# A change to a kernel

A Trainium2 kernel in raw Bass. Each change is traced through the code before it is run; then its result is given, and at the end why.

## The inputs

From the reference program:

~~~python
kernel_name = 'mk_decoder_preln_d1_seqx_r8_2ab441'
~~~

The reference program's inputs, by name, type and shape:

~~~text
x: float32 [4, 256, 128]
ctx_1024: float32 [4, 256, 128]
L0_attn_W_qkv: float32 [3072, 128]
L0_attn_b_qkv: float32 [3072]
L0_attn_W_o: float32 [128, 1024]
L0_attn_b_o: float32 [128]
L0_xattn_Wq: float32 [128, 128]
L0_xattn_bq: float32 [128]
L0_xattn_Wk: float32 [128, 128]
L0_xattn_bk: float32 [128]
L0_xattn_Wv: float32 [128, 128]
L0_xattn_bv: float32 [128]
L0_xattn_Wo: float32 [128, 128]
L0_xattn_bo: float32 [128]
L0_ffn_Wr: float32 [128, 8]
L0_ffn_br: float32 [8]
L0_ffn_W1: float32 [8, 128, 512]
L0_ffn_b1: float32 [8, 512]
L0_ffn_W2: float32 [8, 512, 128]
L0_ffn_b2: float32 [8, 128]
~~~

## The kernel

This version passes the check below. Parts that the changes do not touch are left out, as marked.

~~~python
from contextlib import ExitStack
import concourse.bass as bass
from concourse import mybir
F32 = mybir.dt.float32
F32R = mybir.dt.float32r
BF16 = mybir.dt.bfloat16
U32 = mybir.dt.uint32
ALU = mybir.AluOpType
ACT = mybir.ActivationFunctionType
AX = mybir.AxisListType.X
P = 128
B, S, D = 4, 256, 128
NT = B * S // P
TPB = S // P
H, E1 = 16, 64
HP = H // 2
DH = 8
NE, HID = 8, 512
NC = HID // P
EPS_LN, EPS_RMS = 1e-5, 1.1920929e-07
MASKED = -1.0e38
WARM_UP = 13
PARTS_Q = (0, 0, 0, 1, 1, 2)
PARTS_K = (0, 1, 2, 0, 1, 0)
MAX_ROW = DH * len(PARTS_Q)
LAST = D - 1
LOW = 32
LAST_HALF = NE // 2
DT, ST = TPB, NT - TPB
PAIRS = 2 * ST * P
CAP = 256
SPARE = PAIRS // (CAP + 1)
NS = NE + SPARE
ROW = D + 4
ORDER = tuple(range(NE // 2)) + tuple(j for i in range(SPARE) for j in ((NE + i, NE // 2 + i) if i < NE // 2 else (NE + i,)))
# ... lines 36 to 42 stand in the diff
    if value > 0:
        eng.wait_ge(sem, value)
def decoder_layer(nc, x, ctx_in, w_qkv, b_qkv, w_o, b_o, wq, bq, wk, bk, wv, bv, wo, bo,
                  wr, br, w1, b1, w2, b2, out):
    ctx = ExitStack()
    with ctx:
        def sb(name, shape, dt=F32):
            return ctx.enter_context(nc.sbuf_tensor(name, shape, dt))
        def sem(name):
            return ctx.enter_context(nc.semaphore(name))
        resid = sb("resid", [P, NT, D])
        def overlay(*layouts):
            made = []
            for n, layout in enumerate(layouts):
                kept = ctx if n == len(layouts) - 1 else ExitStack()
                made += [kept.enter_context(nc.sbuf_tensor(name, [P, cols], dt)) for name, cols, dt in layout]
                if kept is not ctx:
                    kept.close()
            return made
        w_in, q_mem0, hid_hi, hid_lo = overlay([("w_in", 4096, F32)], [("q_mem0", 8192, BF16)],
                                               [("hid_hi", 2048, F32R), ("hid_lo", 2048, F32R)])
        w_nat = w_in[:, 0:3072].rearrange("p (hh c d) -> p hh c d", c=3, d=D)
        wv_c = w_in[:, 3072:4096].rearrange("p (hh d) -> p hh d", d=D)
        wk_mem, g_hi, ctxT, k_f, ovw, q_mem1 = overlay(
            [("wk_blk", 2048, F32), ("g_hi", 2048, F32R)], [("ctxT", 1024, F32), ("k_f", 1024, F32)],
            [("ovw", 4096, F32R)], [("q_mem1", 8192, BF16)])
        ovw = ovw[:, :].rearrange("p (r k n) -> p r k n", r=2, k=4)
        hid = [w[:, :].rearrange("p (c n) -> p c n", c=NC) for w in (hid_hi, hid_lo)]
        wk_blk = wk_mem[:, :].rearrange("p (hh n) -> p hh n", n=2 * D)
        q_mem = [q_mem0, q_mem1]
        q_st = [q_mem[b // 2][:, :].rearrange("p (r g n) -> p r g n", r=2, g=HP)[:, b % 2] for b in range(B)]
        px, w2_hi, g_lo, t_hi, t_lo = overlay(
            [("px", 4096, F32), ("w2_hi", 4096, F32R)],
            [("g_lo", 2048, F32R), ("t_hi", 3072, F32R), ("t_lo", 3072, F32R)])
        G = [w[:, :].rearrange("p (h n) -> p h n", n=D) for w in (g_hi, g_lo)]
        t_ring = [w[:, :].rearrange("p (h q) -> p h q", q=S) for w in (t_hi, t_lo)]
        yg = px[:, 0:PAIRS].rearrange("p (n d) -> p n d", d=D)
        px = px[:, :].rearrange("p (r n) -> p r n", r=2)
        wvT, v_sb, w1_hi = overlay([("wvT", 2048, F32R), ("v_sb", 2048, F32)], [("w1_hi", 4096, F32R)])
        wvT = wvT[:, :].rearrange("p (i n) -> p i n", i=2)
        v_sb = v_sb[:, :].rearrange("p (k n) -> p k n", k=2)
        p01, w1_lo, w2_lo, w1_raw, w2_raw = overlay(
            [("p01", H * S + H * P + HP * S, F32)], [("w1_lo", 4096, F32R), ("w2_lo", 4096, F32R)],
            [("w1_raw", 4096, F32), ("w2_raw", 4096, F32)])
        p0 = p01[:, 0:H * S].rearrange("p (h q) -> p h q", h=H)
        p1 = p01[:, H * S:H * S + H * P].rearrange("p (h q) -> p h q", h=H)
        zT = p01[:, H * S + H * P:].rearrange("p (c q) -> p c q", c=HP)
        wq_c = p01[:, 0:1024].rearrange("p (hh d) -> p hh d", d=D)
        wo_nat = p01[:, 6144:7168]
        ctx_nat = p01[:, 7168:8192].rearrange("p (t d) -> p t d", d=D)
        w1_p = [w[:, :].rearrange("p (e n) -> p e n", n=HID) for w in (w1_hi, w1_lo)]
        w2_p = [w[:, :].rearrange("p (n d) -> p n d", d=D) for w in (w2_hi, w2_lo)]
        w1_last = sb("w1_last", [P, LAST_HALF, HID])
        b_nat = sb("b_nat", [P, HP, 3])
        wgtT, yrow, woT = overlay([("wgtT", DT * P, F32R), ("yrow", 2 * CAP, F32)], [("woT", HP * D, F32)])
        yrow = yrow[:, :].rearrange("p (r n) -> p r n", r=2)
        woT = woT[:, :].rearrange("p (c d) -> p c d", d=D)
        n_parts, w1_late, nT, x_f = overlay([("n_parts", 2 * NT * P, F32R)], [("w1_late", LAST_HALF * HID, F32)], [("nT", NT * P, F32), ("x_f", 1024, F32)])
        last_halves = w1_last, w1_late[:, :].rearrange("p (e n) -> p e n", n=HID)
        n_parts = n_parts[:, :].rearrange("p (i n) -> p i n", i=2)
        x_f = x_f[:, :].rearrange("p (r n) -> p r n", r=2)
        negmax = sb("negmax", [P, 2, H])
        psums = sb("psums", [P, 2, H])
        rsum = sb("rsum", [P, 2, H])
        norm = sb("norm", [P, NT, D])
        stats = sb("stats", [P, NT, 6])
        mv = sb("mv", [P, 3, NT, 2])
        rstd = sb("rstd", [P, 3, NT])
        tmp8 = sb("tmp8", [P, 3, NT])
        negm = sb("negm", [P, 3, NT])
        x_hi, k_part = overlay([("x_hi", 1024, F32R)], [("k_part", 3 * NT * P, BF16)])
        k_part = k_part[:, :].rearrange("p (i n) -> p i n", i=3)
        xr, k_st = overlay([("xr", 2 * NS * ROW, F32)], [("k_st", HP * NT * P, BF16)])
        xr = xr[:, :].rearrange("p (n d) -> p n d", d=ROW)
        k_mem = k_st
        k_st = k_st[:, :].rearrange("p (g n) -> p g n", g=HP)
        v_pad = sb("v_pad", [P, NT, (DH + 1) * H + 32])
        v_heads = v_pad[:, :, 0:(DH + 1) * H].rearrange("p t (h d) -> p t h d", d=DH + 1)
        n2T = sb("n2T", [P, S])
        q_f, q_r, q_part, x_lo = overlay([("q_f", S, F32), ("q_r", S, F32), ("q_part", 3 * S, BF16)],
                                         [("x_lo", 1024, F32R)])
        q_part = q_part[:, :].rearrange("p (i n) -> p i n", i=3)
        x_p = [w[:, :].rearrange("p (r n) -> p r n", r=2) for w in (x_hi, x_lo)]
        mneg = sb("mneg", [P, TPB, H])
        m_rest = sb("m_rest", [P, TPB, H])
        m_split = sb("m_split", [P, TPB, 2, 3, HP], BF16)
        m_part = sb("m_part", [3 * H, S], BF16)
        o_raw = sb("o_raw", [P, 4, S])
        k_r = o_raw[:, :, :].rearrange("p a n -> p (a n)")
        yT, y_dense = o_raw[:, 0:2, :], o_raw[:, 2, :]
        r_den = sb("r_den", [P, TPB, 16])
        o_n = sb("o_n", [P, TPB, D])
        oT = sb("oT", [P, S])
        wx = sb("wx", [P, 4, D])
        wqk = sb("wqk", [P, 2, D])
        bqk = sb("bqk", [P, 2])
        brow = sb("brow", [P, 3, D])
        wr_sb = sb("wr_sb", [P, NE])
        wr_last = sb("wr_last", [P, NE])
        b2_sb = sb("b2_sb", [P, D])
        pick_f = sb("pick_f", [P, NE])
        pick = sb("pick", [P, NE, P], F32R)
        ident = sb("ident", [P, P])
        ident_b = sb("ident_b", [P, P], BF16)
        mask = sb("mask", [P, 4, P], BF16)
        half = sb("half", [P, NT])
        score = sb("score", [P, NT, NE])
        top = sb("top", [P, NT, 8])
        top_i = sb("top_i", [P, NT, 8], U32)
        top_f = sb("top_f", [P, NT, 2])
        iota8 = sb("iota8", [P, NE])
        gate = sb("gate", [P, 4, NT])
# ... lines 155 to 157 left out
        xrow = sb("xrow", [P, ST, 2, ROW])
        pad = sb("pad", [P, ROW])
# ... lines 160 to 163 left out
        hots = [sb(f"hot{g}", [P, 2 * (t1 - t0) + 1, NE], BF16) for g, (t0, t1) in enumerate(ROUTED[:2])]
# ... lines 165 to 181 left out
        b2col = sb("b2col", [P, NS])
        xs = nc.dram_tensor("xs", [NS * CAP, ROW], F32, kind="Internal").ap()
        ys = nc.dram_tensor("ys", [PAIRS, D], F32, kind="Internal").ap()
        ps = ctx.enter_context(nc.psum_tensor("ps", [P, 8, 512], F32))
# ... lines 186 to 203 left out
        s_mv2, s_n2, s_xb2 = sem("s_mv2"), sem("s_n2"), sem("s_xb2")
        s_misc, s_misc_ev = sem("s_misc"), sem("s_misc_ev")
        s_qpart, s_qfree = sem("s_qpart"), sem("s_qfree")
        s_qst = [sem(f"s_qst{b}") for b in range(B)]
        s_mst = [sem(f"s_mst{b}") for b in range(B)]
        s_mx, s_mx_ev, s_msplit = sem("s_mx"), sem("s_mx_ev"), sem("s_msplit")
        s_st, s_px, s_pv, s_pv_ev = sem("s_st"), sem("s_px"), sem("s_pv"), sem("s_pv_ev")
        s_mv3, s_n3 = sem("s_mv3"), sem("s_n3")
        s_wdiff, s_wr = sem("s_wdiff"), sem("s_wr")
        s_wlast = [sem(f"s_wlast{i}") for i in range(2)]
        s_whi, s_wlo, s_w2hi, s_w2lo = sem("s_whi"), sem("s_wlo"), sem("s_w2hi"), sem("s_w2lo")
        s_pick, s_b2, s_zero = sem("s_pick"), sem("s_b2"), sem("s_zero")
        s_b1 = [sem(f"s_b1{i}") for i in range(2)]
        s_score, s_ed, s_wgt = sem("s_score"), sem("s_ed"), sem("s_wgt")
        s_gt, s_xf, s_xhi, s_xlo = sem("s_gt"), sem("s_xf"), sem("s_xhi"), sem("s_xlo")
        s_h, s_ha, s_hd, s_y = sem("s_h"), sem("s_ha"), sem("s_hd"), sem("s_y")
        s_yT = sem("s_yT")
        s_tab, s_init, s_copied, s_hot, s_pos, s_spare = (
            sem(n) for n in ("s_tab", "s_init", "s_copied", "s_hot", "s_pos", "s_spare"))
        s_xs, s_xr = sem("s_xs"), [sem(f"s_xr{i}") for i in range(3)]
        s_ovw = [sem(f"s_ovw{i}") for i in range(2)]
        s_b2T, s_yev, s_gate = sem("s_b2T"), sem("s_yev"), sem("s_gate")
        s_rank, s_rank_ev = sem("s_rank"), sem("s_rank_ev")
        s_ys = [sem(f"s_ys{i}") for i in range(2)]
        s_yg, s_sum = [sem(f"s_yg{i}") for i in range(B - 1)], sem("s_sum")
# ... lines 229 to 236 stand in the diff
            for (i, s0), ns in ((it, counts), (it2, counts2)):
                for s, n in enumerate(ns, s0):
# ... lines 239 to 244 stand in the diff
            1: [("T", 0, 4)],
            2: [("Z", -1, 2), ("T", 0, 5)],
            3: [("Z", -1, 3)],
            4: [("PJ", -1), ("T", 0, 6), ("T", 0, 7)],
            5: [("V", 0, 0)],
            6: [("n2T", -1), ("V", 0, 1), ("T", 1, 0)],
            7: [("T", 1, 1)],
            8: [("Z", 0, 0), ("T", 1, 2)],
            9: [("q", -1), ("Z", 0, 1)],
            10: [("T", 1, 3)],
        }
        slots = [[("T", 0, 0)], [("T", 0, 1)]]
        for b in range(B):
            at = {s: [(kind, b + db, *n) for kind, db, *n in units if 0 <= b + db < B] for s, units in BESIDE.items()}
            if b == 0:
                at = {s: [k for k in units if k not in (("T", 0, 4), ("T", 0, 5))] for s, units in at.items()}
                for s, u in zip((0, 1, 2, 2), range(2, 6)):
                    at.setdefault(s, []).append(("T", 0, u))
            for s in range(12):
                slot = [("S", b, s)]
                units = sorted(at.get(s, []), key=lambda k: IN_SLOT.index(k[0]))
                if b == 0 and s < 10:
                    units += [("P", 0, s)]
                maxima_now, turn = max_plan.get((b, s), ([], []))
                units = maxima_now[:1] + units + maxima_now[1:] + turn
                slots.append(slot + units)
        last = B - 1
        for b in range(B):
# ... lines 273 to 288 stand in the diff
                if b == 0:
                    slot += tail.get(g, [])
                if g in (2, 4, 6):
                    slot += [("CO", b, g // 2 - 1)]
                if g == 0 and 1 <= b < last:
                    slot += [("CO", b - 1, 3)]
                slot += maxima_now[1:2] + turn + (tail.get(g, []) if b else []) + maxima_now[2:] + more.get((b, g), [])
                slots.append(slot)
        x_units, i = [], 0
        while i < len(SEQ):
            n = 2 if SEQ[i + 1:i + 2] and SEQ[i + 1][0] == SEQ[i][0] else 1
            x_units.append(tuple(range(i, i + n)))
            i += n
        x_of = {i: (x, h) for x, tiles in enumerate(x_units) for h, i in enumerate(tiles)}
        x_kind = [SEQ[tiles[0]][0] for tiles in x_units]
        slots.append([("CO", last, 3), ("oq0", last), ("oT0", last), ("W2", 0, 5), ("oq1", last), ("oT1", last),
                      ("wo", last), ("W2", 0, 6), ("OV", 0), ("WU", 0)])
        beside = {(0, 1, "h"): [("W2", 0, 7)], (2, 0, "h"): [("NT", 2)], (2, 1, "h"): [("RT", 2)],
                  (3, 0, "h"): [("EX", 0)], (3, 1, "h"): [("GS", 0), ("EX", 1)], (4, 0, "h"): [("EX", 2)],
                  (4, 1, "h"): [("GT", 0)], (5, 1, "h"): [("WT", 0), ("GS", 1)]}
        y_done = {}
        for i in range(len(SEQ) + 1):
            slot = [("X", x) for x, tiles in enumerate(x_units) if x == i == 0 or x and tiles[0] == i + 1]
            for u in range(2):
                if i:
                    slot += [("Y", i - 1, u)]
# ... lines 315 to 321 left out
                    slot += [("H", i, u)]
                slot += beside.get((i, u, "h"), [])
            if i == NS + 2:
                slot += [("B2", 0)]
            slots.append(slot)
        slots.append([("YD", 0), ("YO", 0)])
        MISC = ("PJ", "n2T", "q", "mT", "oq0", "oT0", "oq1", "oT1", "wo", "NT", "RT", "WT", "BT", "YT", "YO")
        misc_at = {k: i for i, k in enumerate(k for slot in slots for k in slot if k[0] in MISC)}
        X_BANK, R_BANK = 6, 5
        ring = [k for slot in slots for k in slot if k[0] in "TVZ"]
        ring_bank = {k: 3 + i % 3 for i, k in enumerate(ring)}
        G_BANK, Y_BANK = (0, 1, 2, 7), {"D": 4, "S": 3}
        def score_bank(k):
            return k % 3
        def out_bank(m):
            return 3 + m % 2
        def hidden_bank(n):
            return (5, 1, 2, 0)[n % NC]
        def last_in(bank, users):
            return max((n for n, used in users if used == bank), default=-1)
        score_banks = [score_bank(k) for k in range(2 * HP * B)]
        hidden_banks = [hidden_bank(n) for n in range(2 * len(SEQ))]
        flat = [k for slot in slots for k in slot]
        max_bank, max_before, in_bank = {}, {}, {}
        z_all = flat.index(("Z", B - 1, 3))
        for at, key in enumerate(flat):
# ... lines 348 to 355 stand in the diff
        block = ctx.enter_context(nc.Block())
        def split(eng, step, dst, src, rest, done, before):
            eng.tensor_copy(dst[0], src).then_inc(done, 1)
            eng.wait_ge(done, before + 1)
            step(eng.tensor_tensor(rest, src, dst[0], ALU.subtract))
            eng.tensor_copy(dst[1], rest).then_inc(done, 1)
            eng.wait_ge(done, before + 2)
            eng.tensor_tensor(dst[2], rest, dst[1], ALU.subtract).then_inc(done, 1)
        def split_q(eng, step, b):
            eng.wait_ge(s_misc_ev, misc_at[("q", b)] + 1)
            if b >= 1:
                eng.wait_ge(s_qst[b - 1], 16 * 12)
            split(eng, step, [q_part[:, i, :] for i in range(3)], q_f[:, :], q_r[:, :], s_qpart, 3 * b)
        def load_qkv(eng, i):
            eng.dma_start(w_in[:, 768 * i:768 * (i + 1)].rearrange("p (hh n) -> p hh n", hh=2),
                          w_qkv.rearrange("(hh p c) d -> p hh (c d)", p=P, c=3)[:, 2 * i:2 * i + 2, :]
                          ).then_inc(s_w[i], 16)
        @block.sync
        def _(sp):
            for i in range(2):
                sp.dma_start(resid[:, 4 * i:4 * i + 4, :], x.rearrange(tiles, p=P)[:, 4 * i:4 * i + 4, :]
                             ).then_inc(s_x[i], 16)
            for i in (0, 2):
                load_qkv(sp, i)
            sp.dma_start(wo_nat, w_o).then_inc(s_wo, 16)
            sp.dma_start(ctx_nat, ctx_in.rearrange(tiles, p=P)).then_inc(s_ctx, 16)
            for i, w in enumerate((wq, wk, wv, wo)):
                sp.dma_start(wx[:, i, :], w).then_inc(s_wx, 16)
            with nc.allow_non_contiguous_dma(reason="128 biases, in the order of the permuted columns"):
                for i, v in enumerate((bq, bk)):
                    for par in range(2):
                        sp.dma_start(bqk[64 * par:64 * par + 64, i:i + 1],
                                      v[64 * par:64 * par + 64].rearrange("(g d) -> d g", d=DH)).then_inc(s_ffnb, 16)
            for i, v in enumerate((b_o, bv, bo)):
# ... lines 390 to 395 left out
            for par in range(2):
                for n, part in enumerate(PARTS_K):
                    r = 64 * par + DH * n
                    sp.dma_start(k_st[r:r + DH, :, :], k_part[64 * par:64 * par + 64, part, :]).then_inc(s_kst, 16)
            def stack_q(b):
                sp.wait_ge(s_qpart, 3 * (b + 1))
                sp.wait_ge(s_qfree, b // 2 + 1)
                for par in range(2):
                    for n, part in enumerate(PARTS_Q):
                        r = 64 * par + DH * n
                        sp.dma_start(q_st[b][r:r + DH, :, S * par:S * par + S],
                                     q_part[64 * par:64 * par + 64, part, :]
                                     ).then_inc(s_qst[b], 16)
            def stack_m(b):
                sp.wait_ge(s_misc_ev, misc_at[("mT", b)] + 1)
                for par in range(2):
                    r = 64 * par + MAX_ROW
                    sp.dma_start(q_st[b][r:r + 3, :, S * par:S * par + S], m_part[24 * par:24 * par + 24, :]
# ... lines 414 to 419 left out
            sp.dma_start(xs.rearrange("(n p) d -> p n d", p=P), pad[:, :].unsqueeze(1).to_broadcast([P, 2 * NS, ROW])
# ... lines 421 to 430 left out
            sp.wait_ge(s_misc, misc_at[("PJ", B - 1)] + 1)
# ... lines 432 to 457 left out
            for i, (n0, n1) in enumerate(XR_PARTS):
                sp.dma_start(xr[:, 2 * n0:2 * n1, :], xs.rearrange("(n p) d -> p n d", p=P)[:, 2 * n0:2 * n1, :]
                             ).then_inc(s_xr[i], 16)
            def spare_weights(o):
# ... lines 462 to 464 left out
                for k, w in enumerate((w1_hi, w1_lo, w2_hi, w2_lo)):
# ... lines 466 to 469 left out
            sp.wait_ge(s_st, 2 * HP * B)
# ... lines 471 to 473 left out
            for n in range(2):
                sp.wait_ge(s_ys[n], 32 * len(range(n, NS, 2)))
            for b in range(B - 1):
# ... lines 477 to 479 left out
            for b in range(B - 1):
# ... lines 481 to 484 left out
            sp.dma_start(out.rearrange(tiles, p=P)[:, ST:NT, :], resid[:, ST:NT, :]).then_inc(s_out, 16)
            sp.wait_ge(s_out, 16 * B)
        @block.gpsimd
        def _(pool):
# ... lines 489 to 532 left out
            pool.wait_ge(s_n1, NT)
            pool.wait_ge(s_wx, 112)
            pool.tensor_tensor(resid[:, :, :], resid[:, :, :],
                               brow[:, 0:1, :].to_broadcast([P, NT, D]), ALU.add).then_inc(s_xb, 1)
            pool.wait_ge(s_set_ev, KEYS_OUT)
            split(pool, step, [k_part[:, i, :] for i in range(3)], k_f[:, :], k_r, s_kpart, 0)
            pool.memset(q_mem0[:, :].bitcast(F32), 0.0).then_inc(s_qfree, 1)
# ... lines 540 to 550 left out
            def norm_3(b):
                if b == B - 1:
                    pool.wait_ge(s_misc, misc_at[("n2T", b)] + 1)
                    step(pool.memset(norm[:, ST:NT, LAST:D], 1.0))
# ... lines 555 to 588 left out
            def collect(j):
                pool.wait_ge(s_misc_ev, misc_at[("YT", j)] + 1)
                for h in range(2):
                    pool.indirect_dma_start(ys, bass.IndirectOffsetOnAxis(xr[:, 2 * ORDER[j] + h, D:D + 1].bitcast(U32), 0),
# ... lines 593 to 626 left out
            pool.wait_ge(s_t_lo, HP * B)
# ... lines 628 to 630 left out
            pool.wait_ge(s_misc, misc_at[("PJ", B - 1)] + 1)
# ... lines 632 to 666 left out
            for j in range(NS):
                collect(j)
            for b in range(B - 1):
                add_pairs(b)
        @block.tensor
        def _(pe):
# ... lines 673 to 699 left out
            def ring_free(key):
                k = ring.index(key)
                if k >= 3:
                    kind, b, i = ring[k - 3]
                    if kind == "T":
                        pe.wait_ge(s_t_lo, HP * b + i + 1)
# ... lines 706 to 709 left out
                return ps[:, ring_bank[key], :]
            def n_of(c0, n):
                return [n_parts[:, i, c0:c0 + n] for i in range(2)]
            def t_of(b, u):
                if b == 0:
                    pe.wait_ge(s_set_lo, 2 + u // 2)
                bank = ring_free(("T", b, u))
                for h in (2 * u, 2 * u + 1):
                    last = products(bank[:, S * (h % 2):S * (h % 2) + S], [g[:, h, :] for g in G], n_of(S * b, S))
                last.then_inc(s_t, 1)
            def prepare(n):
                bank = 6 + n % 2
# ... lines 722 to 731 left out
                cols = ps[:, bank, :].rearrange("p (c n) -> p c n", n=P)
# ... lines 733 to 739 left out
                for c in range(4):
# ... lines 741 to 747 left out
                    elif n < 8:
                        if c == 0:
                            last = pe.matmul(ps[:, bank, :], wqk[:, 1, :], ctxT[:, 512 * (n % 2):512 * (n % 2) + 512],
# ... lines 751 to 754 left out
            def scores(b, s):
                k = 12 * b + s
                ge(pe, s_exp, k - 2)
                bank = ps[:, k % 3, :]
                if s % 3 < 2:
                    u = HP * b + 2 * (s // 3) + s % 3
                    pe.wait_ge(s_t_lo, u + 1)
                    for a, t in ((0, 0), (1, 0), (0, 1)):
                        pe.matmul(bank, n_parts[:, a, S * b:S * b + P], t_ring[t][:, 2 * (u % 6):2 * (u % 6) + 2, :],
                                  start=(a + t == 0), stop=False)
                    pe.matmul(bank.rearrange("p (h q) -> p h q", h=2)[:, :, 0:P], ident_b[:, :], mask[:, 0:2, :],
                              start=False, stop=True).then_inc(s_sc, 1)
                else:
                    u = HP * b + 2 * (s // 3)
                    for a, t in ((0, 0), (1, 0), (0, 1)):
                        pe.matmul(bank, n_parts[:, a, S * b + P:S * b + S], t_ring[t][:, 2 * (u % 6):2 * (u % 6) + 4, P:S],
                                  start=(a + t == 0), stop=False)
                    pe.matmul(bank, ident_b[:, :], mask[:, :, :], start=False, stop=True).then_inc(s_sc, 1)
            def values(b, i):
# ... lines 774 to 776 left out
                bank = ring_free(("V", b, i))
                kt, hf = i % 2, i // 2
                products(bank, n_of(S * b + P * kt, P), [wvT[:, j, 512 * hf:512 * hf + 512] for j in range(2)]
                         ).then_inc(s_v, 1)
            def heads_out(b, zu):
                bank = ring_free(("Z", b, zu))
                pe.wait_ge(s_exp, 12 * b + 3 * zu + 3)
                pe.wait_ge(s_v_ev, 4 * b + 2 * (zu // 2) + 2)
                for pair in (2 * zu, 2 * zu + 1):
                    c0 = S * (pair % 2)
                    for kt in range(2):
                        for hp in range(2):
                            h = 2 * pair + hp
                            v = v_sb[:, kt, E1 * h:E1 * h + E1]
                            o = bank[64 * hp:64 * hp + 64, c0:c0 + S]
# ... lines 792 to 796 left out
            def project(b):
# ... lines 798 to 800 left out
                pe.wait_ge(s_z_ev, 4 * b + 4)
                for i in range(TPB):
                    for c in range(HP):
                        last = pe.matmul(ps[:, 7, P * i:P * i + P], zT[:, c, P * i:P * i + P], woT[:, c, :],
                                         start=(c == 0), stop=(c == HP - 1))
                last.then_inc(s_misc, 1)
            def misc(key):
                if misc_at[key] == 0:
                    pe.wait_ge(s_vx_ev, 2)
                ge(pe, s_misc_ev, misc_at[key])
            def query(b, n):
                if n == 0:
                    misc(("n2T", b))
                    pe.wait_ge(s_n2, TPB * (b + 1))
                    for i in range(TPB):
                        last = pe.transpose(ps[:, 7, P * i:P * i + P], norm[:, TPB * b + i, :], ident[:, :])
                else:
                    misc(("q", b))
                    last = pe.matmul(ps[:, 7, 0:S], wqk[:, 0, :], n2T[:, :], start=True, stop=True)
                last.then_inc(s_misc, 1)
            def max_scores(b, u):
                g, qt = u // 2, u % 2
                if u == 0:
                    pe.wait_ge(s_qst[b], 16 * 12)
                    if b == 0:
                        pe.wait_ge(s_kst, 16 * 12)
# ... lines 827 to 835 stand in the diff
            def max_turn(b):
                misc(("mT", b))
                pe.wait_ge(s_msplit, b + 1)
                for i in range(TPB):
                    last = pe.matmul(ps[0:3 * H, 7, P * i:P * i + P], m_split[:, i, :, :, :].rearrange("p r n g -> p (r n g)"),
                                     ident_b[:, :], start=True, stop=True)
                last.then_inc(s_misc, 1)
            def cross_scores(b, g, kt):
                if g == 0 and kt == 0:
                    pe.wait_ge(s_mst[b], 16 * 2)
                k = 2 * (HP * b + g) + kt
                if k < 3:
                    pe.wait_ge(s_exp, 12 * B - 2 + k)
                else:
                    pe.wait_ge(s_px, last_in(score_banks[k], enumerate(score_banks[:k])) + 1)
                pe.matmul(ps[:, score_banks[k], :], k_st[:, g, S * b + P * kt:S * b + P * kt + P], q_st[b][:, g, :],
                          start=True, stop=True).then_inc(s_st, 1)
            def cross_out(b, g4):
                pe.wait_ge(s_px, 16 * b + 4 * g4 + 4)
                m = 2 * b + g4 // 2
                if m < 2:
                    pe.wait_ge(s_z_ev, 4 * B)
                else:
                    pe.wait_ge(s_pv_ev, last_in(out_bank(m), ((n, out_bank(n)) for n in range(m))) + 1)
                for kt in range(2):
                    for j in range(4):
# ... lines 862 to 866 left out
            def out_step(b, n):
# ... lines 868 to 877 left out
                else:
                    misc(("wo", b))
# ... lines 880 to 883 left out
            def expert_step(kind, n):
                misc((kind, n))
                if kind == "NT":
                    pe.wait_ge(s_n3, ROUTED[n][1])
                    for i, t in enumerate(range(*ROUTED[n])):
                        rows = norm[:, t, :] if t >= ST else xrow[:, t, 0, 0:D]
                        last = pe.transpose(ps[:, 7, P * i:P * i + P], rows, ident[:, :])
                elif kind == "RT":
                    pe.wait_ge(s_pick, 3)
                    for i, t in enumerate(range(*ROUTED[n])):
                        last = pe.matmul(ps[:, 7, NE * i:NE * i + NE], nT[:, P * t:P * t + P], wr_sb[:, :],
                                         start=True, stop=True)
                elif kind == "BT":
                    pe.wait_ge(s_b2, 32)
                    last = pe.transpose(ps[:, 7, 0:P], b2_sb[:, :], ident[:, :])
                elif kind == "WT":
                    pe.wait_ge(s_wgt, 1)
                    for t in range(DT):
                        last = pe.transpose(ps[0:LOW + NE, 7, P * t:P * t + P], wgt_p[:, t, :].bitcast(F32), ident[:, :])
                elif kind == "YT":
                    pe.wait_ge(s_yev, n + 1)
                    for h in range(2):
                        last = pe.transpose(ps[:, 7, P * h:P * h + P], yT[:, n % 2, P * h:P * h + P], ident[:, :])
                else:
                    pe.wait_ge(s_yT, 1)
                    for t in range(DT):
                        last = pe.transpose(ps[:, 7, P * t:P * t + P], y_dense[:, P * t:P * t + P], ident[:, :])
                last.then_inc(s_misc, 1)
            def ranks(g):
# ... lines 913 to 919 stand in the diff
                pe.wait_ge(s_hot, 2 * g + 1)
                count = ps[:, R_BANK, 0:NE * (n + 1)].rearrange("p (j e) -> p j e", e=NE)
                pe.matmul(count, below[:, :], one[:, :, :], start=True, stop=False)
                if g == 1:
                    pe.wait_ge(s_hot, 2)
                    pe.matmul(count, ones[:, :], seen[:, :].unsqueeze(1).to_broadcast([P, n + 1, NE]), start=False, stop=False)
                for j in range(n):
                    last = pe.matmul(count[:, j + 1:n + 1, :], ones[:, :], one[:, j:j + 1, :].to_broadcast([P, n - j, NE]),
                                     start=False, stop=(j == n - 1))
                last.then_inc(s_rank, 1)
            def rows_in(x):
                if x == 0:
                    pe.wait_ge(s_mx_ev, 16 * B)
                elif x_kind[x - 1] == "D":
                    pe.wait_ge(s_xf, x_kind[:x].count("D"))
                else:
                    pe.wait_ge(s_xlo, x)
                if x == x_kind.index("D"):
                    pe.wait_ge(s_misc_ev, misc_at[("WT", 0)] + 1)
                for n, i in enumerate(x_units[x]):
                    kind, j = SEQ[i]
                    if kind == "D":
                        last = pe.matmul(ps[:, X_BANK, CAP * n:CAP * n + CAP], pick[:, j, :], wgtT[:, :], start=True, stop=True)
                    else:
                        j = ORDER[j]
                        pe.wait_ge(s_xr[next(q for q, (n0, n1) in enumerate(XR_PARTS) if j < n1)], 16)
                        for h in range(2):
                            c0 = CAP * n + P * h
                            last = pe.transpose(ps[:, X_BANK, c0:c0 + P], xr[:, 2 * j + h, 0:D], ident[:, :])
                last.then_inc(s_gt, 1)
            def warm():
                pe.wait_ge(s_px, last_in(1, enumerate(score_banks)) + 1)
                for i in range(WARM):
                    pe.matmul(ps[:, 1, :], ident_b[:, :], mask[:, :, :], start=True, stop=True)
            def hidden(i, u):
# ... lines 955 to 958 left out
                bank = hidden_banks[n]
# ... lines 960 to 965 left out
                before = last_in(bank, enumerate(hidden_banks[:n]))
                if before >= 0:
                    pe.wait_ge(s_hd, before + 1)
                elif bank < 3:
                    pe.wait_ge(s_px, last_in(bank, enumerate(score_banks)) + 1)
                else:
                    pe.wait_ge(s_rank_ev, 2)
                for n in range(2):
# ... lines 974 to 978 left out
                    last = products(ps[:, bank, CAP * n:CAP * n + CAP], w,
                                    [part[:, x % 2, CAP * half_x:CAP * half_x + CAP] for part in x_p])
                last.then_inc(s_h, 1)
            def combine(i, u):
                kind, at = SEQ[i]
                j = ORDER[at] if kind == "S" else at
                bank = ps[:, Y_BANK[kind], 0:CAP]
                if u == 0 and (kind == "D" or j < NE):
                    pe.wait_ge(s_w2lo, j + 1)
                if at == 0 and u == 0:
                    pe.wait_ge(s_pv_ev, last_in(Y_BANK[kind], ((m, out_bank(m)) for m in range(2 * B))) + 1)
# ... lines 990 to 994 left out
                for n in range(2):
# ... lines 996 to 1001 left out
                    pe.matmul(bank, w[0], h[0], start=(opens and n == 0), stop=False)
                    pe.matmul(bank, w[1], h[0], start=False, stop=False)
                    last = pe.matmul(bank, w[0], h[1], start=False, stop=(closes and n == 1))
# ... lines 1005 to 1007 left out
            for at, slot in enumerate(slots):
                if at == 2:
                    n_turn(1)
                for kind, b, *i in slot:
# ... lines 1012 to 1025 left out
                    elif kind == "MX":
                        max_scores(b, *i)
                    elif kind == "mT":
# ... lines 1029 to 1031 left out
                    elif kind == "CO":
                        cross_out(b, *i)
                    elif kind in ("oq0", "oT0", "oq1", "oT1", "wo"):
                        out_step(b, ("oq0", "oT0", "oq1", "oT1", "wo").index(kind))
# ... lines 1036 to 1045 left out
                    elif kind == "PS":
                        ranks(b)
                    elif kind in ("NT", "RT", "BT", "WT", "YT", "YO"):
                        expert_step(kind, b)
        @block.scalar
        def _(act):
# ... lines 1052 to 1086 left out
            def t_high(b, u):
                k = HP * b + u
                act.wait_ge(s_t, k + 1)
                if k >= 6:
                    last_use = k - 6
                    act.wait_ge(s_sc, 12 * (last_use // HP) + 3 * (last_use % HP // 2) + 3)
                bank = ps[:, ring_bank[("T", b, u)], :]
                act.copy(t_ring[0][:, 2 * (k % 6):2 * (k % 6) + 2, :], bank.rearrange("p (h q) -> p h q", h=2)
                         ).then_inc(s_t_hi, 1)
            def probabilities(b, u):
                k = 12 * b + u
                act.wait_ge(s_max, k + 1)
                bank = ps[:, k % 3, :]
# ... lines 1100 to 1104 left out
                for i, h in enumerate(heads):
                    dst = p0[:, h, :] if kt == 0 else p1[:, h, :]
                    last = act.activation(dst, bank[:, n * i:n * i + n], ACT.Exp, bias=negmax[:, kt, h:h + 1],
# ... lines 1108 to 1117 left out
            def max_out(b):
                act.wait_ge(s_misc, misc_at[("mT", b)] + 1)
# ... lines 1120 to 1127 left out
            def cross_probabilities(b, g, kt):
                k = 2 * (HP * b + g) + kt
# ... lines 1130 to 1132 left out
                act.activation(px[:, (g // 2) % 2, c0:c0 + 512], ps[:, score_banks[k], :], ACT.Exp,
                               scale=SCALE_X).then_inc(s_px, 1)
            def cross_copy(b, i):
# ... lines 1136 to 1138 left out
                if i == 0:
                    ge(act, s_misc, misc_at[("oq1", b - 1)] + 1 if b else 0)
# ... lines 1141 to 1182 left out
            def expert_copy(kind, n):
# ... lines 1184 to 1187 left out
                elif kind == "NT":
# ... lines 1189 to 1205 left out
            for at, slot in enumerate(slots):
# ... lines 1207 to 1211 left out
                for kind, b, *i in slot:
# ... lines 1213 to 1220 left out
                    elif kind == "mT":
# ... lines 1222 to 1224 left out
                    elif kind == "CO" and i[0] % 2 == 1:
                        cross_copy(b, i[0] // 2)
                    elif kind in ("oT0", "oT1"):
                        out_copy(b, int(kind == "oT1"))
                    elif kind == "WS":
                        weight_high(*i)
                    elif kind == "W2":
# ... lines 1232 to 1236 left out
                    elif kind == "XC":
# ... lines 1238 to 1240 left out
                    elif kind in ("NT", "EX", "BT", "WT", "YD"):
                        expert_copy(kind, b)
        @block.vector
        def _(dve):
# ... lines 1245 to 1285 left out
            def t_low(b, u):
                k = HP * b + u
                dve.wait_ge(s_t_hi, k + 1)
                bank = ps[:, ring_bank[("T", b, u)], :]
                heads = slice(2 * (k % 6), 2 * (k % 6) + 2)
                dve.tensor_tensor(t_ring[1][:, heads, :], bank.rearrange("p (h q) -> p h q", h=2),
# ... lines 1292 to 1341 left out
            def cross_max(b, u):
                g, qt = u // 2, u % 2
                dve.wait_ge(s_mx, 16 * b + u + 1)
                dve.tensor_reduce(mneg[:, qt, :].rearrange("p (r g) -> p r g", r=2)[:, :, g],
                                  ps[:, max_bank[("MX", b, u)], :].rearrange("p (h k) -> p h k", h=2), AX, ALU.max,
                                  negate=True).then_inc(s_mx_ev, 1)
            def split_max(b):
                whole = mneg[:, :, :].rearrange("p t (r g) -> p t r g", r=2)
                rest = m_rest[:, :, :].rearrange("p t (r g) -> p t r g", r=2)
                part = [m_split[:, :, :, i, :] for i in range(3)]
                if b >= 1:
                    dve.wait_ge(s_misc, misc_at[("mT", b - 1)] + 1)
                dve.wait_ge(s_mx_ev, 16 * (b + 1))
                step(dve.tensor_copy(part[0], whole))
                step(dve.tensor_tensor(rest, whole, part[0], ALU.subtract))
                step(dve.tensor_copy(part[1], rest))
                dve.tensor_tensor(part[2], rest, part[1], ALU.subtract).then_inc(s_msplit, 1)
# ... lines 1359 to 1362 left out
            def cross_normalise(b, qt):
# ... lines 1364 to 1366 left out
                for par in range(2):
                    src = turned[:, :, :, :].rearrange("p g (a r) c -> p g a r c", r=2)[:, :, :, par, 0:DH]
                    den = r_den[:, qt, :].rearrange("p (g a r) -> p g a r", g=4, r=2)[:, :, :, par]
                    last = (dve.tensor_tensor(o_n[:, qt, 64 * par:64 * par + 64].rearrange("p (g a d) -> p g a d", g=4, d=DH),
                                           src, den.unsqueeze(3).to_broadcast([P, 4, 2, DH]), ALU.mult))
                last.then_inc(s_misc_ev, 1)
            def cross_residual(b):
                dve.wait_ge(s_misc, misc_at[("wo", b)] + 1)
                dve.wait_ge(s_xb2, b + 1)
                residual(2, b, s_misc_ev, misc_at[("wo", b)] + 1, s_mv3)
            def best_two(n):
                t0, t1 = ROUTED[n]
                ts = slice(t0, t1)
                dve.wait_ge(s_misc, misc_at[("RT", n)] + 1)
                dve.tensor_copy(score[:, ts, :], ps[:, 7, 0:(t1 - t0) * NE].rearrange("p (t e) -> p t e", e=NE)
                                ).then_inc(s_misc_ev, 1)
                dve.wait_ge(s_misc_ev, misc_at[("RT", n)] + 1)
# ... lines 1384 to 1407 left out
            def gates():
                ts = slice(ST, NT)
# ... lines 1410 to 1462 left out
            def spares():
# ... lines 1464 to 1477 left out
                dve.tensor_reduce(b2col[:, NE:NS], spare[:, 1, :, :], AX, ALU.add).then_inc(s_spare, 1)
            def gated(x):
# ... lines 1480 to 1483 left out
                dve.tensor_tensor(x_f[:, n % 2, :].rearrange("p (e q) -> p e q", e=2),
                                  ps[:, X_BANK, :].rearrange("p (e q) -> p e q", e=2),
                                  nT[:, ST * P:NT * P].unsqueeze(1).to_broadcast([P, 2, CAP]), ALU.mult).then_inc(s_xf, 1)
# ... lines 1487 to 1501 left out
            def finish_rows():
                dve.wait_ge(s_misc, misc_at[("YO", 0)] + 1)
                dve.wait_ge(s_n3, NT)
                dve.tensor_tensor(resid[:, ST:NT, :], ps[:, 7, 0:CAP].rearrange("p (t d) -> p t d", d=D),
                                  resid[:, ST:NT, :], ALU.add).then_inc(s_misc_ev, 1)
            pending = []
            for slot in slots[2:]:
# ... lines 1509 to 1511 left out
                    pending, fresh = fresh, pending
                else:
                    fresh, pending = pending + fresh, []
                for kind, b, u in fresh:
                    if kind == "T":
                        t_low(b, u)
                    else:
                        prepare_low(u - 2)
                for kind, b, *i in slot:
                    if kind == "V":
                        values_out(b, *i)
                    elif kind == "P" and i[0] >= 8:
                        cross_values(i[0] - 8)
                    elif kind == "PJ":
                        self_residual(b)
                    elif kind == "MX":
                        cross_max(b, *i)
                        if i[0] == 2 * HP - 1:
                            split_max(b)
                    elif kind in ("oq0", "oq1"):
                        cross_normalise(b, int(kind == "oq1"))
                    elif kind == "wo":
                        cross_residual(b)
                    elif kind == "RT":
                        best_two(b)
                    elif kind == "GT":
# ... lines 1538 to 1544 stand in the diff
                    elif kind == "OV":
                        spares()
                    elif kind == "H":
                        relu_low(b, *i)
                    elif kind == "X":
                        if x_kind[b] == "D":
                            gated(b)
                        rows_low(b)
                    elif kind == "YT":
                        rows_out(b)
                    elif kind == "YO":
                        finish_rows()
_INS = ['x', 'ctx_1024', 'L0_attn_W_qkv', 'L0_attn_b_qkv', 'L0_attn_W_o', 'L0_attn_b_o',
        'L0_xattn_Wq', 'L0_xattn_bq', 'L0_xattn_Wk', 'L0_xattn_bk', 'L0_xattn_Wv', 'L0_xattn_bv',
        'L0_xattn_Wo', 'L0_xattn_bo', 'L0_ffn_Wr', 'L0_ffn_br', 'L0_ffn_W1', 'L0_ffn_b1', 'L0_ffn_W2', 'L0_ffn_b2']
def kernel(**inputs):
    import numpy as _np
    import concourse.bacc as _bacc
    from concourse import mybir as _mybir
    from concourse.bass_utils import run_bass_kernel_spmd as _run
    nc = _bacc.Bacc("TRN2", target_bir_lowering=False, num_devices=1)
    arrays, args = {}, []
    for name in _INS:
        a = _np.ascontiguousarray(inputs[name])
        arrays[f"in_{name}"] = a
        args.append(nc.dram_tensor(f"in_{name}", a.shape, _mybir.dt.from_np(a.dtype), kind="ExternalInput").ap())
    shape = arrays["in_x"].shape
    args.append(nc.dram_tensor("out_dram", shape, _mybir.dt.float32, kind="ExternalOutput").ap())
# ... lines 1573 to 1575 left out
~~~

## The check

Each version is built for the chip and then run in the instruction-level simulator with its race detector on. The run must end, and the outputs must be finite and agree with the reference within bounds. A version can fail by a data race, a semaphore race, a deadlock, NaN or inf, wrong values, a read of memory that it has not written, or a refusal by the build. The simulator fills memory that was never written with NaN and refuses most reads of bytes that still belong to an earlier tile. The race detector takes semaphore waits and drains, with what follows from them, as order. Queue order serves between TensorE's matmuls and transposes, except in the row-tile case below; on another engine it does not order a compute instruction's write after an earlier compute instruction's read, whatever the distance. It also counts as data races, when nothing orders them, two engines on one PSUM bank and 32-partition quadrant, reads included; two matmuls from different row tiles of one tiling mode into one bank and quadrant; and two Pool instructions in which different Q7 cores both read or both write the same 16 partitions, the cores being counted from each operand's start partition. A wait on an engine's compute instruction covers its earlier compute instructions. Most reads of SBUF or PSUM bytes last written under another tensor's name are refused, padding included.

## Change 1, to the kernel above

~~~diff
--- before.py
+++ after.py
@@ -36,7 +36,7 @@
 SEQ = tuple([("S", j) for j in range(NS)] + [("D", e) for e in range(NE)])
 ROUTED = ((0, 2 * TPB), (2 * TPB, ST), (ST, NT))
 FIRST_OUT = 3
-WARM = 24
+WARM = 8
 TWO_ONES = 1.0 + 0x3F80 / 2.0 ** 23
 SCALE_X = float(DH) ** -0.5
 def ge(eng, sem, value):
@@ -229,8 +229,8 @@
         tiles = "b (i p) d -> p (b i) d"
         MAXIMA = (((2, 5), (1, 1, 1, 2, 2, 1, 1), (3, 0), (1, 1, 2, 2, 1), (3, 5)),
                   ((3, 5), (1, 2, 1, 2, 2, 1, 1), (B, 0), (2, 2, 2), (B, 4)),
-                  ((B, 3), (1, 2, 2, 2, 2), (B + 1, 0), (1, 2, 2, 2), (B + 1, 4)),
-                  ((B + 1, 5), (2, 3, 3), (B + 2, 0), (3, 3, 1, 1), (B + 2, 5)))
+                  ((B, 3), (1, 2, 2, 2, 2), (B + 1, 0), (1, 2, 2, 2), (B + 1, 4)))
+        MX_BESIDE = 6
         max_plan = {}
         for b, (it, counts, it2, counts2, turn) in enumerate(MAXIMA):
             units = [("MX", b, u) for u in range(2 * HP)]
@@ -239,6 +239,8 @@
                     max_plan.setdefault((i, s), ([], []))[0].extend(units[:n])
                     units = units[n:]
             max_plan.setdefault(turn, ([], []))[1].append(("mT", b))
+        for u in range(MX_BESIDE):
+            max_plan.setdefault((B + 2, u), ([], []))[0].append(("MX", B - 1, u))
         IN_SLOT = ("V", "T", "n2T", "q", "Z", "PJ")
         BESIDE = {
             0: [("V", -1, 2), ("V", -1, 3)],
@@ -273,16 +275,18 @@
             units = [("oq0", b - 1), ("oT0", b - 1), ("oq1", b - 1), ("oT1", b - 1), ("wo", b - 1)] if b else \
                 [("V", last, 2), ("V", last, 3), ("Z", last, 2), ("Z", last, 3), ("PJ", last), ("n2T", last), ("q", last)]
             tail = {}
-            for g, unit in zip(((0, 0, 1, 2, 3, 5.5, 6.5), (1.5, 2.5, 3, 4.5, 5.5), (0.5, 1.5, 2, 3, 3.5), (-1, 0, 0.5, 1.5, 2))[b], units):
+            for g, unit in zip(((0, 0, 1, 2, 3, 5.5, 6.5), (1.5, 2.5, 3, 4.5, 5.5), (0.5, 1.5, 2, 3, 3.5), ())[b], units):
                 tail.setdefault(g, []).append(unit)
             more = {(1, 4): [("WS", 0, 0)], (1, 5): [("WS", 0, 1)], (1, 6): [("WS", 0, 2)],
                     (1, 7): [("WS", 0, 3), ("BT", 0)], (2, 0): [("WS", 0, 4)], (2, 1): [("WS", 0, 5)],
-                    (2, 2): [("WS", 0, 6)], (2, 3): [("WS", 0, 7)], (2, 4): [("XC", 0)], (2, 5): [("W2", 0, 0)],
-                    (2, 7): [("W2", 0, 1), ("NT", 0)], (3, 0): [("XC", 1), ("PS", 0)], (3, 1): [("W2", 0, 2)],
-                    (3, 2): [("PX", 0)], (3, 3): [("W2", 0, 3)], (3, 4): [("NT", 1)], (3, 5): [("RT", 1), ("XC", 2)],
-                    (3, 6): [("W2", 0, 4)], (3, 6.5): [("PS", 1)]}
+                    (2, 4): [("WS", 0, 6), ("XC", 0)], (2, 6): [("NT", 0), ("WS", 0, 7)], (2, 7): [("RT", 0), ("W2", 0, 0)],
+                    (3, 0): [("PS", 1)], (3, 0.5): [("PL", 1)], (3, 3): [("W2", 0, 4)]}
             if b == last:
-                slots.append([("CO", b - 1, 3), ("RT", 0), ("oq0", b - 1)])
+                rest = [("MX", b, u) for u in range(MX_BESIDE, 2 * HP)]
+                slots.append(rest[0:1] + [("CO", b - 1, 3)] + rest[1:3] + [("PS", 0), ("XC", 1), ("oq0", b - 1)] + rest[3:4] +
+                             [("oT0", b - 1), ("W2", 0, 1), ("oq1", b - 1)] + rest[4:5] + [("oT1", b - 1), ("PL", 0),
+                              ("W2", 0, 2), ("wo", b - 1)] + rest[5:] + [("W2", 0, 3), ("mT", b), ("PX", 0), ("NT", 1), ("XC", 2),
+                              ("RT", 1)])
             for g in range(HP):
                 maxima_now, turn = max_plan.get((B + b, g), ([], []))
                 slot = [("CS", b, g, 0)] + tail.get(g - 0.5, []) + more.get((b, g - 0.5), []) + maxima_now[:1] + [("CS", b, g, 1)]
@@ -348,8 +352,11 @@
             if key[0] == "MX":
                 n = len(max_bank)
                 bank = 6 if at < z_all or n % 2 == 0 else 5
+                if key[1] == B - 1 and key[2] >= MX_BESIDE:
+                    bank = (0, 1, 2, 6)[(key[2] - MX_BESIDE) % 4]
                 max_bank[key], max_before[key], in_bank[bank] = bank, in_bank.get(bank, 0), n + 1
         first_in_5 = next(k for k in max_bank if max_bank[k] == 5)
+        all_in_5 = in_bank[5]
         XR_PARTS = ((0, 2), (2, 6), (6, NS))
         N1T_OUT = 6
         KEYS_OUT = N1T_OUT + 8
@@ -827,9 +834,12 @@
                         pe.wait_ge(s_vx_ev, 1)
                 if ("MX", b, u) == first_in_5:
                     pe.wait_ge(s_z_ev, 4 * B)
+                bank = max_bank["MX", b, u]
+                if bank < 3 and max_before["MX", b, u] == 0:
+                    pe.wait_ge(s_px, last_in(bank, enumerate(score_banks[:2 * HP * (B - 1)])) + 1)
                 ge(pe, s_mx_ev, max_before[("MX", b, u)])
                 for par in range(2):
-                    last = pe.matmul(ps[:, max_bank[("MX", b, u)], S * par:S * par + S],
+                    last = pe.matmul(ps[:, bank, S * par:S * par + S],
                                      q_st[b][:, g, S * par + P * qt:S * par + P * qt + P],
                                      k_st[:, g, S * b:S * b + S], start=True, stop=True)
                 last.then_inc(s_mx, 1)
@@ -913,7 +923,7 @@
                 one = hots[g]
                 n = one.shape[1] - 1
                 if g == 0:
-                    pe.wait_ge(s_mx_ev, 16 * B)
+                    pe.wait_ge(s_mx_ev, all_in_5)
                 else:
                     pe.wait_ge(s_rank_ev, g)
                 pe.wait_ge(s_tab, 9)
@@ -1538,7 +1548,7 @@
                         gates()
                     elif kind == "GS":
                         two_gates(b)
-                    elif kind == "PS":
+                    elif kind == "PL":
                         places(b)
                     elif kind == "PX":
                         carry()
~~~

### Trace

1. Hunks in order.
 - `WARM` goes from 24 to 8, so fewer filler matmuls into bank 1.
 - `MAXIMA` loses its batch-3 row and `MX_BESIDE = 6` appears.
 - A new loop puts MX(3,0..5), one each, into (B+2,0..5).
 - `tail` for the last batch is emptied and `more` is rearranged. The slot before batch 3's scores now holds MX(3,6..15), CO(2,3), PS 0, PL 0, oq0..wo of batch 2, W2 1..3, mT 3, PX, NT 1, XC 1 and 2, RT 1.
 - Late maxima get banks 0, 1, 2, 6, and `all_in_5` is recorded.
 - `max_scores` gains a wait on s_px. `ranks(0)` waits for `all_in_5` rather than 64.
 - The DVE runs `places` at a new key, "PL".

2. WARM: `warm()` waits on s_px for bank 1, and its products are overwritten by later started groups. Eight instead of 24 changes time only.

3. Are all 64 maxima still listed once? Batch 2 has (1,2,2,2,2) = 9 from (B,3) and (1,2,2,2) = 7 from (B+1,0), which is 16. Batch 3 has u=0..5 in the plan and `rest` u=6..15. The slices `rest[0:1]`, `[1:3]`, `[3:4]`, `[4:5]`, `[5:]` cover ten. mT 3 stands once, after u=15. In the batch-2 slots each `maxima_now` has at most one entry, taken by `[:1]`, and `[1:2]` and `[2:]` are empty. Nothing is lost.

4. Banks. The three earlier batches give n = 0..47. For MX(3,0..5), n = 48..53 and all come after `z_all`, so banks are 6,5,6,5,6,5. `in_bank[5]` ends at 54 and `in_bank[6]` at 53. MX(3,6) has n = 54, bank 0, before = 0. u=7 is bank 1, u=8 is bank 2, u=9 is bank 6 with before = 53. u=10 is bank 0 with before = 55, u=11 bank 1 with 56, u=12 bank 2 with 57, u=13 bank 6 with 58, u=14 bank 0 with 59, u=15 bank 1 with 60. The DVE increments s_mx_ev in the same order, so each value names the previous reader of that bank.

5. Do u=6, 7, 8 overwrite scores that the ACT is still reading? Score banks are k%3 and batches 0..2 use k = 0..47. The last uses are 45, 46 and 47, so `pe.wait_ge(s_px, ... + 1)` gives 46, 47, 48. All those scores stand in earlier slots, so the waits can be met, and they cover the exp reads of these banks.

6. Opposite direction: score k = 48 goes into bank 0, and its printed wait is `s_px` >= 46, which says nothing of the DVE reading MX(3,14). Is there a conflict? `cross_scores(3,0,0)` first does `pe.wait_ge(s_mst[b], 16 * 2)`. That DMA follows `misc_at[("mT", 3)] + 1`, which follows the mT matmuls, which wait for `s_msplit` 4. `split_max(3)` waits `s_mx_ev, 16 * (b + 1)` = 64. Every late maximum in banks 0, 1, 2 has therefore been read before any batch-3 score. For bank 6, `rows_in(0)` still waits for 64.

7. `ranks(0)` in bank 5 now starts while maxima continue. After MX(3,5) no maximum has bank 5, and 54 is the DVE's read of that one. Ring users of bank 5 ended before `first_in_5`, which waits `s_z_ev, 4 * B`. `ranks(1)` waits `s_rank_ev` 1 and the hidden units wait 2, so the bank passes on in order as long as `places` increments s_rank_ev; the body of `places` is left out.

8. Does DVE order deadlock with PS and PL apart? The PE meets PS 0 after MX(3,8), and needs s_hot 1 from group 0. RT 0 is in (2,7), one slot earlier, and NT 0 in (2,6). The DVE meets PL 0 after MX(3,10), by which time the PE has passed PS 0. Then come PX and RT 1, then PS 1 at the end of (3,0), and PL 1 at key 0.5, which `more.get((b, g - 0.5), [])` takes at g = 1. The order places 0, carry, best_two 1, places 1 is the old one.

9. The misc chain through bank 7 is oq0, oT0, oq1, oT1, wo of batch 2, then mT 3, NT 1, RT 1. `misc_at` is built from the same slots, so PE order and s_misc_ev numbers agree. The evacuating engines are DVE, ACT, DVE, ACT, DVE, ACT, ACT, DVE. MX(3,10) waits for 55, which the DVE gives before oq0. MX(3,11..15) come after wo on both PE and DVE. oq0 follows CO(2,3), whose ACT copy is ahead of oT0. No printed edge points back.

10. NT 0 needs `s_n3` 4, the tiles of batches 0 and 1. wo(1) has tail key 3.5 in batch 2, so it runs in slot g = 4, and NT 0 in g = 6 lies after it. NT 1 needs 6, and wo(2) stands earlier in its slot.

11. NT 0 is now before WS 7. nT lies on w1_late: does the ACT overwrite bytes still wanted? w1_late starts at the same place and holds four blocks of 512 columns. NT 0 writes nT columns 0..511, the first block only. WS 0..6 are before it. If the blocks are experts 4..7, the first belongs to WS 4, and WS 7's is columns 1536..2047, in x_f. The readers of w1_late are left out, so this rests on the layout. NT 1 comes after WS 7, as before.

12. W2 0 used to follow mT 3 on the ACT, and now W2 0..3, NT 0 and RT 0 precede it. Could the SP sit at `stack_m(3)` with their loads behind it? The SP lines between the PJ wait and XR_PARTS are left out. WS 0..7 preceded mT 3 in the old order too, so the w1 loads cannot be behind it; w2 and wr cannot be placed from print. The same holds for the Pool's order. Nothing printed shows a cycle.

13. Pool towards `norm_3(2)`: PS 0, PL 0, XC 1 and W2 2 are before wo(2), as in the old order (W2 2 in (3,1), wo at 2). W2 3 is still ahead of NT 1, and W2 4 still after it. A Pool order that suited the old sequence suits this one in these respects.

14. Operands: the moved matmuls keep shapes [128, 256] into one half bank each, 512 columns a bank, and `bank` there is an integer index as `ps` expects. No space grows. "PL" falls through the printed PE chain, which has no else.

15. Weighing: the riskiest new access is the maxima in banks 0..2 against batch-3 scores, closed by the `s_mst[b]` wait in front of them. What is left is a possible deadlock in unprinted SP or Pool order, with some doubt over w1_late. The forecast is that it passes.

Verdict before the run: it passes the check (chance of passing: 77 in 100).

### Result

The version failed with a data race.

~~~text
RaceCondition: Single-core race (core 0)
WRITE(xr) without proper synchronization with prior op READ(k_st) which is PE instruction #1046, but this WRITE is only synchronized with PE instructions through #1045. The current op is SDMA packets on HWDGE queue of SP (qSPDynamicHW) engines 0,1,2,3,4,5,6,7,8,9,10,11,12,13,14,15 (#105 on engine 0).
Prior Instruction I-2293 :  PE Matmult wait:S[s_px]>=48 out=[dt.float32@ps_set+1024:[[4096, 128], [1, 512]]] in=[dt.bfloat16@q_mem1_set+4608:[[8192, 128], [1, 512]], dt.bfloat16@k_st_set+1792:[[8192, 128], [1, 128]]] start_tensor_calc=True stop_tensor_calc=True tile_size=(128, 128) tile_position=(0, 0)  update:S[s_st]++1
Current Instruction I-178 :  SP DMACopy out=[dt.float32@xr_set+528:[[3432, 128], [132, 8], [1, 132]]] in=[dt.float32@xs_set+67584:[[132, 128], [16896, 8], [1, 132]]] queue=qSPDynamicHW mode=Copy oob_is_err=True cce_op=AluOpType.bypass single_packet=False ant_dge_precooked=True  update:S[s_xr1]+=16
~~~

## Trying a fix

The SP load of `xr` part 1 (offset 528, 8 blocks of 132) writes bf16 columns 1056 to 3167 of the memory shared with `k_st`. PE #1046 reads `k_st` from 1792 = 1024 + 768: g = 1, b = 3, kt = 0, with k = 50. The load is ordered only through #1045. No printed wait ties it to `s_st`; the order likely came through `places(1)` and the scatter. Before, `PS` 1 followed `CS(3,7,0)`, after every read inside `xr`, whose 3432 floats end at column 6864. The change's `(3, 0): [("PS", 1)]` puts it before `CS(3,1,0)`. Part 2 has the same gap for groups 3 to 5. Each part needs its own `s_st` wait; placed at the loads, this keeps the early ranks.

~~~diff
--- before.py
+++ after.py
@@ -464,4 +464,5 @@
             sp.wait_ge(s_xs, 16 * 2 * ST)
             for i, (n0, n1) in enumerate(XR_PARTS):
+                sp.wait_ge(s_st, 2 * (HP * (B - 1) + -(-4 * n1 * ROW // (NT * P))))
                 sp.dma_start(xr[:, 2 * n0:2 * n1, :], xs.rearrange("(n p) d -> p n d", p=P)[:, 2 * n0:2 * n1, :]
                              ).then_inc(s_xr[i], 16)
~~~

The parts end at bf16 columns 1056, 3168 and 6864, so they end within the first 2, 4 and 7 groups and wait for `s_st` 52, 56 and 62. These counts cover every score that reads those bytes, and the maxima before them. All are below the 64 that SP awaits next, so a new deadlock is unlikely. The remaining risk is another overlay in left-out code that leaned on the late `PS` 1, or a fault in the expert phase not yet reached. Chance of passing: 84 in 100.

The patched version passed the check.

The pass confirms that the loads of `xr` lacked order behind batch 3's scores; the patched version was not run on a chip. It cures the fault and keeps the early ranks. "Each part needs its own `s_st` wait" is false: part 0 needs 50, which `ranks(1)` follows already; parts 1 and 2 need 54 and 60. Each wait in the patch is 2 higher than its part needs, which is safe. The route through `places(1)` was a guess at left-out lines.

## Why change 1 failed

The deciding rule is the check's own: only semaphore waits and drains, with what follows from them, order a DMA's write after an engine's read. The Trainium skill's overview agrees that engines synchronise only through semaphores. Before the change, the one batch 3 score behind `PS` 1 was g = 7, kt = 1, which reads from byte 16128, past the 13728 bytes of `xr`. A chip could overwrite keys before they are read; not run.

The trace in hindsight. Step 8 stopped short, though what it states of the order holds. It took PS 1 "at the end of (3,0)" and closed on "is the old one", comparing the order of PS, PL, `carry` and `best_two` only for deadlock. It never compared PS 1 with the scores it now precedes, and no step visited `xr, k_st = overlay(...)`.

The printed code shows the risk. SPARE = 1536 // 257 = 5 gives NS = 13, and so the size of `xr`. Batch 3's keys start at byte 2048·g + 1536, so g = 0 to 5 lie inside `xr` and g = 6 and 7 outside. The new place leaves g = 1 to 5 behind PS 1. The printed SP wait for all 64 scores stands only after the `xr` loads.

Step 15 therefore ranked the wrong access as riskiest. The PSUM counts in steps 4 to 6 hold on recount. The w1_late doubt of step 11 named no fault, and the patched version leaves those lines alone.

To carry over. When a unit that starts a chain of DMAs is moved earlier, list the readers it overtakes and compare their byte ranges with every buffer the chain writes through an overlay. The old order may have been safe only because the readers left behind it lay past that buffer's end.
